# A change to a kernel

A Trainium2 kernel in raw Bass. Each change is traced through the code before it is run; then its result is given, and at the end why.

## The inputs

From the reference program:

~~~python
kernel_name = 'mk_decoder_preln_d2_seqx_r4_c74ec9'
~~~

The reference program's inputs, by name, type and shape:

~~~text
x: float32 [32, 112, 256]
ctx_768: float32 [32, 375, 192]
L0_attn_W_qk: float32 [256, 1024]
L0_attn_b_qk: float32 [1024]
L0_attn_W_v: float32 [256, 512]
L0_attn_b_v: float32 [512]
L0_attn_W_out: float32 [512, 256]
L0_attn_b_out: float32 [256]
L0_attn_ln_gamma: float32 [256]
L0_attn_ln_beta: float32 [256]
L0_xattn_Wq: float32 [256, 256]
L0_xattn_bq: float32 [256]
L0_xattn_Wk: float32 [256, 192]
L0_xattn_bk: float32 [256]
L0_xattn_Wv: float32 [256, 192]
L0_xattn_bv: float32 [256]
L0_xattn_Wo: float32 [256, 256]
L0_xattn_bo: float32 [256]
L0_ffn_gate_w: float32 [256, 8]
L0_ffn_gate_b: float32 [8]
L0_ffn_w1: float32 [8, 256, 1024]
L0_ffn_b1: float32 [8, 1024]
L0_ffn_w2: float32 [8, 1024, 256]
L0_ffn_b2: float32 [8, 256]
L1_attn_ln_g: float32 [256]
L1_attn_ln_b: float32 [256]
L1_attn_W_in: float32 [256, 1152]
L1_attn_b_in: float32 [1152]
L1_attn_W_out: float32 [512, 256]
L1_attn_b_out: float32 [256]
L1_attn_gamma_q: float32 [128]
L1_attn_beta_q: float32 [128]
L1_attn_gamma_k: float32 [128]
L1_attn_beta_k: float32 [128]
L1_xattn_norm_g: float32 [256]
L1_xattn_norm_b: float32 [256]
L1_xattn_tnorm_g: float32 [192]
L1_xattn_tnorm_b: float32 [192]
L1_xattn_Wq: float32 [256, 256]
L1_xattn_bq: float32 [256]
L1_xattn_Wk: float32 [192, 256]
L1_xattn_bk: float32 [256]
L1_xattn_Wv: float32 [192, 256]
L1_xattn_bv: float32 [256]
L1_ffn_router_w: float32 [8, 256]
L1_ffn_w1: float32 [8, 256, 512]
L1_ffn_w2: float32 [8, 512, 256]
~~~

## The kernel

This version passes the check below. Parts that the changes do not touch are left out, as marked.

~~~python
from contextlib import ExitStack
import numpy as np
import concourse.bass as bass
from concourse import mybir
ALU = mybir.AluOpType
ACT = mybir.ActivationFunctionType
F32 = mybir.dt.float32
AX_X = mybir.AxisListType.X
P = 128
EPS = 1e-5
GROUP = 4
ONE = 1
# ... lines 13 to 20 left out
class Chain:
    def __init__(self, eng, sem, before=0, length=None):
        self.eng, self.sem, self.before, self.length, self.n = eng, sem, before, length, 0
    def __call__(self, ins):
        self.n += 1
        ins.then_inc(self.sem, 1)
        self.eng.wait_ge(self.sem, self.before + self.n)
    def close(self):
        assert self.length == self.n, (self.length, self.n)
def decoder(nc, d, out):
    B, T, D = d["x"].shape
    NG = B // GROUP
    GT = GROUP * T
    KD = D // P
    NKV = d["ctx_768"].shape[1]
    DC = d["ctx_768"].shape[2]
    KB = 125
    NJ = NKV // KB
    C1 = DC - P
    XH, XD = 16, D // 16
# ... lines 41 to 44 left out
    E = 8
    SLOTS = 2 * P
    HALVES = (2 * B * T - E) // P + E
    PAIRED = HALVES // 2
    NT = PAIRED + E // 2
    ctx = ExitStack()
    with ctx:
        def sb(name, shape, dt=F32):
            return ctx.enter_context(nc.sbuf_tensor(name, shape, dt))
# ... lines 54 to 70 left out
        psum = ctx.enter_context(nc.psum_tensor("banks", [P, 8, 512], F32))
        bank = [psum[:, i, :] for i in range(8)]
        x = sb("x_res", [T, B, D])
        mv = sb("x_mean_var", [T, B, 2])
        rstd = sb("x_rstd", [T, B])
# ... lines 76 to 109 left out
        def first_stage(name, shape):
            return early.enter_context(nc.sbuf_tensor(name, shape, F32))
# ... lines 112 to 118 left out
        w.bo = first_stage("w_bo", [T, D])
# ... lines 120 to 184 left out
        with nc.Block() as block:
# ... lines 186 to 196 left out
            def _(pool):
# ... lines 198 to 201 left out
                for n in range(2):
                    wt = xa[n]
# ... lines 204 to 206 left out
            def _(dve):
# ... lines 208 to 212 left out
                dve.tensor_tensor(w.bo[:], w.bo[:], bank[0][0:T, 0:D], ALU.add)
# ... lines 214 to 256 left out
        def fold_dve(dve, fold_chain):
# ... lines 258 to 263 left out
            for k in range(KD):
# ... lines 265 to 267 left out
                for wt in (xa[1].wk, xa[1].wv):
                    fold(dve.tensor_scalar(wt[0:n, k, :], wt[0:n, k, :], xa[1].gb[0:n, 4 + k:5 + k], None,
                                           ALU.mult))
            fold.close()
        def bias_rows(pe, n, to, rows_ps):
            for at, bias in ((0, xa[n].bq), (D, xa[n].bk)):
                for m in range(KD):
                    last = pe.matmul(to[0:1, at + m * P:at + (m + 1) * P], bias[:, m:m + 1], ident[:],
                                     start=True, stop=True)
            last.then_inc(rows_ps, 1)
        def rows_by_head(act, by_head, ps, rows_ready):
            for n in range(2):
                turned = ps[0:1, n * D:(n + 1) * D].rearrange("o (p h d) -> o h d p", h=2, d=XD)
                for h in range(2):
                    act.activation(by_head[:, n, h, :].rearrange("o (d p) -> o d p", d=XD), turned[:, h],
                                   ACT.Copy).then_inc(rows_ready, 1)
        def bias_cols(pe, by_head, to, cols_ps):
            for n in range(2):
                for h in range(2):
                    last = pe.matmul(to[:, 2 * n + h:2 * n + h + 1], by_head[:, n, h, :], ident[0:1, 0:1],
                                     start=True, stop=True)
            last.then_inc(cols_ps, 1)
        def bias_by_head(act, n, ps):
            act.activation(xa[n].bq[:], ps[:, 0:2], ACT.Copy, scale=XD ** -0.5)
            act.activation(xa[n].bk[:], ps[:, 2:4], ACT.Copy)
        def weights_by_head(act, n):
            for k in range(2):
                for h in range(2):
                    keys = xa[n].wk[:, k, :].rearrange("c (p h d) -> c h d p", h=2, d=XD)
                    act.activation(xa[n].wkh[:, k, h, :].rearrange("c (d p) -> c d p", d=XD), keys[:, h], ACT.Copy)
                    queries = xa[n].wq[:, k, :].rearrange("c (p h d) -> c h d p", h=2, d=XD)
                    act.activation(xa[n].wqh[:, k, h, :].rearrange("c (d p) -> c d p", d=XD), queries[:, h],
                                   ACT.Copy, scale=XD ** -0.5)
        def mean_var(dve, chain, six, stats, tmp, width):
            chain(dve.tensor_tensor(tmp[:, 0, :], six[:, :, 1], six[:, :, 4], ALU.add))
            chain(dve.tensor_tensor(tmp[:, 1, :], six[:, :, 1], six[:, :, 4], ALU.subtract))
# ... lines 304 to 325 left out
        env.nc, env.d, env.B, env.T, env.D, env.NG, env.GT, env.KD = (
            nc, d, B, T, D, NG, GT, KD)
        env.NKV, env.DC, env.KB, env.NJ, env.C1, env.XH, env.XD, env.AH = (
            NKV, DC, KB, NJ, C1, XH, XD, AH)
        env.AD, env.E, env.bank, env.x, env.mv, env.rstd, env.ident, env.norm_tmp = (
            AD, E, bank, x, mv, rstd, ident, norm_tmp)
        env.stat6, env.scratch, env.w, env.xa, env.sem, env.count, env.start_counts = (
            stat6, scratch, w, xa, sem, count, start_counts)
        env.psum, env.XU, env.SU, env.HALF = psum, XU, SU, HALF
# ... lines 335 to 351 left out
                  gated_attention, lambda e: cross_attention(e, 1), lambda e: experts(e, 1)]
        for stage in stages[:LAST_STAGE]:
            stage(env)
            end_stage()
            if stage is self_attention:
                early.close()
def self_attention(e):
    nc, sem, bank, x, mv, rstd, ident, w = e.nc, e.sem, e.bank, e.x, e.mv, e.rstd, e.ident, e.w
    T, D, B, NG, GT, KD, H, HD = e.T, e.D, e.B, e.NG, e.GT, e.KD, e.AH, e.AD
    UNITS = GROUP * 2
    HU = H // 2
    SCORE, SCW = (bank[0], bank[1]), 256
# ... lines 364 to 372 stand in the diff
        def sb(name, shape):
            return st.enter_context(nc.sbuf_tensor(name, shape, F32))
        y_all = sb("sa_y", [T, B, D])
        y_mv = sb("sa_y_mv", [T, B, 2])
        y_rstd = sb("sa_y_rstd", [T, B])
# ... lines 378 to 384 stand in the diff
        mx = sb("sa_max", [T, 2, HU])
        prob = sb("sa_prob", [T, 2, HU, T])
        probT = sb("sa_probT", [T, 2, HU, T])
        total = sb("sa_total", [T, 2, 2, HU])
        oT = sb("sa_oT", [P, 2, 4, T])
        crows = sb("sa_ctx_rows", [e.KB, CROWS, e.NJ, e.DC])
        count, flag = e.count, sem
        std_asked, std_ready = flag("sa_std_asked"), flag("sa_std_ready")
        pre = flag("sa_pre")
        xn_ready = count("sa_xn_ready")
        xT_ps = count("sa_xT_ps")
        xT_ready = count("sa_xT_ready")
        q_ps, k_ps = count("sa_q_ps"), count("sa_k_ps")
        q_ready, k_ready = count("sa_q_ready"), count("sa_k_ready")
        v_ps = count("sa_v_ps")
        v_act, v_dve = count("sa_v_ready_act"), count("sa_v_ready_dve")
        s_ps = count("sa_scores_ps")
        mx_done = count("sa_max_done")
        shifted = count("sa_shifted")
        exp_done = count("sa_exp_done")
        pT_ps, pT_ready = count("sa_probT_ps"), count("sa_probT_ready")
        pv_ps = count("sa_pv_ps")
        summed, weighed = count("sa_summed"), count("sa_weighed")
        oT_ready = count("sa_oT_ready")
        y_ps, y_done = count("sa_y_ps"), count("sa_y_done")
# ... lines 410 to 421 stand in the diff
            def _(sp):
                for b in range(B):
                    sp.wait_ge(c_read, ONE + least(b - CROWS + 1))
                    rows_of = e.d["ctx_768"][b].rearrange("(j p) c -> p j c", p=e.KB)
                    for at in (slice(0, R16), slice(R16, e.KB)):
# ... lines 427 to 433 stand in the diff
                        pe.wait_ge(v_act if n == 0 else v_dve, ONE + g * 2)
                        for s in range(GROUP):
                            last = pe.transpose(to[:, s * T:(s + 1) * T], xn[:, s, n * P:(n + 1) * P],
                                                ident[0:T, 0:T])
                        last.then_inc(xT_ps, 1)
                    if j in ("q", "k"):
                        wt, done, ready, to = (w.q, q_ps, q_ready, JOB[0]) if j == "q" else \
                                              (w.k, k_ps, k_ready, JOB[1])
                        if n == 0:
                            pe.wait_ge(xT_ready, ONE + g * KD + KD)
# ... lines 444 to 450 stand in the diff
                        if n == 0:
                            pe.wait_ge(q_ready, ONE + g * 4 + 4)
                        elif n == 1:
                            pe.wait_ge(k_ready, ONE + g * 4 + 4)
# ... lines 455 to 464 stand in the diff
                        pe.wait_ge(k_ready, ONE + g * 4 + 4)
                    pe.wait_ge(shifted, ONE + least(g * UNITS + u - 1))
                    for i in range(PAIR):
                        for odd in range(2):
                            at = part * SCW + i * T
                            p0 = HD * odd
                            last = pe.matmul(SCORE[odd][0:T, at:at + T],
                                             qT[p0:p0 + HD, r, PAIR * part + i, s * T:(s + 1) * T],
                                             kT[p0:p0 + HD, r, PAIR * part + i, s * T:(s + 1) * T],
                                             start=True, stop=True)
                    last.then_inc(s_ps, 1)
                def turn_prob(g, u):
                    pe.wait_ge(weighed, ONE + g * UNITS + u + 1)
                    pe.wait_ge(pT_ready, ONE + g * UNITS + u)
# ... lines 479 to 489 stand in the diff
                        for odd in range(2):
                            last = pe.matmul(PV[part][odd * HD:(odd + 1) * HD, i * T:(i + 1) * T],
                                             v[:, r, s, 2 * (PAIR * part + i) + odd, :],
                                             probT[:, u % 2, odd * PAIR + i, :], start=True, stop=True)
                    last.then_inc(pv_ps, 1)
                def project(g, s):
                    pe.wait_ge(oT_ready, ONE + g * UNITS + 2 * s + 2)
                    pe.wait_ge(y_done, ONE + g * GROUP + s)
                    for k in range(4):
# ... lines 499 to 534 stand in the diff
                        act.activation(qT[:, r, n, :], JOB[0][:, 0:GT], ACT.Identity,
                                       bias=w.bq[:, n:n + 1]).then_inc(q_ready, 1)
                    if j == "v" and n % 2 == 0:
                        act.wait_ge(v_ps, ONE + g * GROUP + n + 1)
                        act.wait_ge(pv_ps, ONE + least(g * UNITS - UNITS))
                        act.activation(v[:, r, n, :, 0:HD], JOB[0][0:T, :].rearrange("t (h e) -> t h e", e=HD),
                                       ACT.Copy).then_inc(v_act, 1)
                def exp(g, u):
                    act.wait_ge(shifted, ONE + g * UNITS + u + 1)
                    act.activation(prob[:, u % 2], prob[:, u % 2], ACT.Exp, scale=HD ** -0.5).then_inc(exp_done, 1)
                def copy_probT(g, u):
                    act.wait_ge(pT_ps, ONE + g * UNITS + u + 1)
                    act.wait_ge(pv_ps, ONE + least(g * UNITS + u - 1))
                    act.activation(probT[:, u % 2].rearrange("t a b -> t (a b)"), TURNED[0:T, 0:HU * T],
                                   ACT.Copy).then_inc(pT_ready, 1)
                def copy_oT(g, u):
                    s, part = divmod(u, 2)
                    act.wait_ge(pv_ps, ONE + g * UNITS + u + 1)
# ... lines 553 to 588 stand in the diff
                        dve.tensor_scalar(kT[:, r, n, :], JOB[1][:, 0:GT], w.bk[:, n:n + 1], None,
                                          ALU.add).then_inc(k_ready, 1)
                    if j == "v" and n % 2 == 1:
                        dve.wait_ge(v_ps, ONE + g * GROUP + n + 1)
                        dve.wait_ge(pv_ps, ONE + least(g * UNITS - UNITS))
                        dve.tensor_copy(v[:, r, n, :, 0:HD], JOB[1][0:T, :].rearrange("t (h e) -> t h e", e=HD))\
                           .then_inc(v_dve, 1)
                def shift(g, u):
                    dve.wait_ge(s_ps, ONE + g * UNITS + u + 1)
                    at = u % 2 * SCW
                    sc = psum[0:T, 0:2, at:at + PAIR * T].rearrange("t o (i k) -> t o i k", k=T)
                    m4 = mx[:, u % 2, :].rearrange("t (o i) -> t o i", o=2)
                    dve.tensor_reduce(m4, sc, AX_X, ALU.max).then_inc(mx_done, 1)
                    dve.wait_ge(mx_done, ONE + g * UNITS + u + 1)
                    dve.wait_ge(pT_ps, ONE + least(g * UNITS + u - 1))
                    dve.tensor_tensor(prob[:, u % 2].rearrange("t (o i) k -> t o i k", o=2), sc,
                                      wide(m4.unsqueeze(3), 3, T), ALU.subtract).then_inc(shifted, 1)
                def weigh(g, u):
                    dve.wait_ge(exp_done, ONE + g * UNITS + u + 1)
                    dve.tensor_reduce(total[:, u % 2, 0, :], prob[:, u % 2], AX_X, ALU.add).then_inc(summed, 1)
                    dve.wait_ge(summed, ONE + (g * UNITS + u) * 2 + 1)
                    dve.reciprocal(total[:, u % 2, 1, :], total[:, u % 2, 0, :]).then_inc(summed, 1)
                    dve.wait_ge(summed, ONE + (g * UNITS + u) * 2 + 2)
                    dve.tensor_tensor(prob[:, u % 2], prob[:, u % 2], wide(total[:, u % 2, 1, :].unsqueeze(2), 2, T),
                                      ALU.mult).then_inc(weighed, 1)
                def keep_y(g, s):
                    b = g * GROUP + s
                    dve.wait_ge(y_ps, ONE + b + 1)
                    dve.tensor_tensor(y_all[:, b, :], Y[0:T, 0:D], w.bo[:], ALU.add).then_inc(y_done, 1)
                    dve.wait_ge(y_done, ONE + b + 1)
                    dve.memset(e.scratch[0:T, s % GROUP:s % GROUP + 1], 0.0)
                    dve.bn_stats(y_stat[:, b, :], y_all[:, b, :])
                def context_stats(g, s):
                    dve.wait_ge(c_loaded[s % CROWS], (g * (GROUP // CROWS) + s // CROWS) * 32 + 32)
                    dve.memset(e.scratch[:, s:s + 1], 0.0)
# ... lines 624 to 657 stand in the diff
        factors_ready, moved = flag("sa_factors_ready"), count("sa_moved")
        coef = sb("sa_coef", [T, 3, B])
        HALF = 2.0 ** -0.5
        wide_ready, rows_ps, rows_ready, cols_ps = (
            flag("sa_wide_ready"), flag("sa_rows_ps"), flag("sa_rows_ready"), flag("sa_cols_ps"))
        rows = sb("sa_bias_rows", [1, 2, 2, P])
        e.start_counts()
        with nc.Block() as block:
# ... lines 666 to 675 left out
            def _(act):
                e.make_rstd_act(act, y_std, y_asked, y_tmp)
                act.wait_ge(factors_ready, 1)
                with act.Fori(0, NG) as g:
                    for s in range(GROUP):
                        b = g * GROUP + s
                        one = bass.ds(b, 1)
                        act.activation(y_all[:, b, :], y_all[:, b, :], ACT.Identity, bias=coef[:, 2, one],
# ... lines 684 to 693 left out
            def _(dve):
# ... lines 695 to 698 left out
                chain(dve.scalar_tensor_tensor(out=coef[:, 1, :], in0=mv[:, :, 0], scalar=-HALF, in1=rstd[:],
                                               op0=ALU.mult, op1=ALU.mult))
                chain(dve.tensor_scalar(coef[:, 0, :], rstd[:], HALF, 1.0, ALU.mult, ALU.add))
# ... lines 702 to 704 left out
                with dve.Fori(0, NG) as g:
                    n = 3
                    link = Chain(dve, loop_chain, g * n, n)
                    yg = y_all[:, bass.ds(g * GROUP, GROUP), :]
                    xg = x[:, bass.ds(g * GROUP, GROUP), :]
# ... lines 710 to 716 left out
def context_writer(e, layer, first, n, tag, sb):
    nc, sem, bank, ident, d = e.nc, e.sem, e.bank, e.ident, e.d
    H, HD, KB, NJ, NKV, DC, C1, VH = e.XH, e.XD, e.KB, e.NJ, e.NKV, e.DC, e.C1, e.VH
    D = e.D
# ... lines 721 to 724 left out
    TURNED = 4 if layer == 0 else 2
# ... lines 726 to 728 left out
    ctxT = sb(tag + "ctxT", [P, TURNED, 2, NKV])
# ... lines 730 to 742 left out
    def least(m):
        return max(m, 0)
    def load(sp, i):
        r, b = i % LOADS, first + i
        if layer == 0:
            sp.wait_ge(v2_ps, ONE + least(i - LOADS + 1))
# ... lines 749 to 751 left out
        else:
            sp.wait_ge(cT_ps, ONE + least(2 * (i - LOADS + 1)))
# ... lines 754 to 781 left out
    def turn(pe, i):
        pe.wait_ge(cn_ready, ONE + i + 1)
        for k in range(2):
            pe.wait_ge(cT_ready, ONE + least(2 * i + k - 1))
# ... lines 786 to 789 left out
    def project(pe, i):
# ... lines 791 to 794 left out
        for m in range(2):
            pe.wait_ge(k_low, ONE + least(2 * i + m - 1))
            for k in range(2):
                last = pe.matmul(KEYS[m][:, 0:NKV], a.wkh[:, k, m, :], ctxT[:, i % TURNED, k, :],
                                 start=(k == 0), stop=(k == 1))
            last.then_inc(k_ps, 1)
        for js, to, done, ready in ((range(2), V01[i % 2], v01_ps, v01_ready),
                                    (range(2, NJ), V2[i % 2], v2_ps, v2_ready)):
            pe.wait_ge(ready, ONE + least(i - 1))
            for j in js:
                at = j % 2 * D
                for k in range(2):
                    last = pe.matmul(to[0:KB, at:at + D], ctxT[:, i % TURNED, k, j * KB:(j + 1) * KB],
# ... lines 808 to 820 left out
    def copy_cT(act, i):
        for k in range(2):
            act.wait_ge(cT_ps, ONE + 2 * i + k + 1)
            act.wait_ge(v2_ps, ONE + least(i - 1))
            act.activation(ctxT[:, i % TURNED, k, :], TURN[k][:, 0:NKV], ACT.Copy).then_inc(cT_ready, 1)
    def scalar(act, i):
# ... lines 827 to 842 left out
        act.activation(v[0:KB, i % 2, 0:2, :, 0:HD], V01[i % 2][0:KB, :].rearrange("p (c h e) -> p c h e", c=2, e=HD),
                       ACT.Copy).then_inc(v01_ready, 1)
    def presets(dve):
        dve.memset(v[:], 0.0).then_inc(preset, 1)
        dve.wait_ge(preset, 1)
        dve.memset(v[:, :, :, :, HD:VH], 1.0).then_inc(preset, 1)
# ... lines 849 to 855 left out
    def norm(dve, i):
        r = i % LOADS
        dve.wait_ge(ctx_loaded[r], 32 * (i // LOADS) + 32)
        for j in range(NJ):
            row = (first + i) * NJ + j
            last = dve.tensor_scalar(cnat[:, r, j, 0:DC], cnat[:, r, j, 0:DC], e.cmv[:, row, 0:1],
                                     e.crstd[:, row:row + 1], ALU.subtract, ALU.mult)
        last.then_inc(cn_ready, 1)
    def vector(dve, i):
# ... lines 865 to 870 left out
        for m in range(2):
            dve.wait_ge(k_high, ONE + 2 * i + m + 1)
            dve.scalar_tensor_tensor(halves[:, i % 2, m, 1, 0:NKV], KEYS[m][:, 0:NKV], a.bk[:, m:m + 1],
                                     halves[:, i % 2, m, 0, 0:NKV], ALU.add, ALU.subtract).then_inc(k_low, 1)
# ... lines 875 to 882 left out
def project_context(e):
    nc, sem, bank = e.nc, e.sem, e.bank
    B = e.B
    with ExitStack() as st:
        def sb(name, shape, dt=F32):
            return st.enter_context(nc.sbuf_tensor(name, shape, dt))
# ... lines 889 to 933 left out
def cross_attention(e, layer):
    nc, sem, psum, bank, x, mv, rstd, ident, d = e.nc, e.sem, e.psum, e.bank, e.x, e.mv, e.rstd, e.ident, e.d
    T, D, B, NG, KD, H, HD = e.T, e.D, e.B, e.NG, e.KD, e.XH, e.XD
    KB, NJ, NKV = e.KB, e.NJ, e.NKV
    HU, SU, HALF = e.XU, e.SU, e.HALF
    a = e.xa[layer]
    n_ = f"x{layer}_"
    ST = (bank[4], bank[5])
    PV, JOB = bank[6], bank[7]
    NU = GROUP * SU
    SS = SU * NJ
    VW, VH = P // HU, e.VH
# ... lines 946 to 953 left out
    with ExitStack() as st:
        def sb(name, shape, dt=F32):
            return st.enter_context(nc.sbuf_tensor(n_ + name, shape, dt))
# ... lines 957 to 960 left out
        xn = sb("xn", [T, D])
        xnT = sb("xnT", [P, KD, T])
# ... lines 963 to 974 left out
        if layer == 0:
            oT = sb("oT", [P, KD, T])
# ... lines 977 to 981 left out
        xn_ready, xT_ps, xT_ready = count("xn_ready"), count("xT_ps"), count("xT_ready")
        q_ps, q_ready, q_cut = count("q_ps"), count("q_ready"), count("q_cut")
# ... lines 984 to 987 left out
        oT_ps, oT_ready, y_ps = count("oT_ps"), count("oT_ready"), count("y_ps")
        def since(g, per_group, n):
            return max(g * per_group + n, 0) if type(g) is int else g * per_group + n
        def all_groups(eng, group):
            group(0, True, False)
            with eng.Fori(1, NG - 1) as g:
                group(g, False, False)
            group(NG - 1, False, True)
        e.start_counts()
        with nc.Block() as block:
            @block.sync
            def _(sp):
# ... lines 1000 to 1011 left out
                def load_values(g, s):
# ... lines 1013 to 1015 left out
                    sp.dma_start(v[:, r, 0:VROW],
                                 e.v_rows[bass.ds(b, 1)].rearrange("b p n -> p (b n)")).then_inc(v_loaded[r], 16)
# ... lines 1018 to 1032 left out
                def group(g, is_first, last):
                    for s in range(GROUP):
                        if s < GROUP - 2 or not last:
                            to = (g + (s + 2) // GROUP, (s + 2) % GROUP)
                            store_query(*to)
                            load_keys(*to, 0)
                            load_query(*to)
                            load_keys(*to, 1)
                            load_values(*to)
# ... lines 1042 to 1052 left out
            def _(pe):
                def job(g, s, j):
                    b = g * GROUP + s
                    if j == "xT":
                        pe.wait_ge(xn_ready, ONE + b + 1)
                        pe.wait_ge(q_ready, ONE + b)
# ... lines 1059 to 1065 left out
                    if j == "q":
                        pe.wait_ge(xT_ready, ONE + b + 1)
# ... lines 1068 to 1087 left out
                def exponent(g, i):
# ... lines 1089 to 1094 left out
                    to = ST[i % 2][0:KB, 0:HU * T]
# ... lines 1096 to 1103 left out
                def values(g, u):
                    s, q = divmod(u, SU)
                    if q == 0:
                        pe.wait_ge(v_loaded[s % 2], g * (8 * GROUP) + 16 * (s // 2 + 1))
                    pe.wait_ge(o4_ready, ONE + g * NU + u)
                    pe.wait_ge(exp_done, ONE + g * (NU * NJ) + (u + 1) * NJ)
                    for c in range(NJ):
                        for j in range(HU):
                            at = (c * H + q * HU + j) * VH
                            last = pe.matmul(PV[j * VW:(j + 1) * VW, 0:T], v[0:KB, s % 2, at:at + VW],
                                             probT[:, u % 2, c, j, :], start=(c == 0), stop=(c == NJ - 1))
                    last.then_inc(pv_ps, 1)
                def turn_back(g, s, made_next):
                    pe.wait_ge(o4_ready, ONE + g * NU + SU * (s + 1))
                    if made_next:
                        pe.wait_ge(q_ready, ONE + since(g, GROUP, s + 4))
# ... lines 1120 to 1132 left out
                def project(g, s):
                    pe.wait_ge(oT_ready, ONE + g * GROUP + s + 1)
                    for k in range(KD):
                        last = pe.matmul(JOB[0:T, 0:D], oT[:, k, :], a.wo[:, k, :], start=(k == 0), stop=(k == KD - 1))
                    last.then_inc(y_ps, 1)
                def group(g, is_first, last):
# ... lines 1139 to 1172 left out
            def _(act):
                e.make_rstd_act(act, std_ready, std_asked, e.norm_tmp)
                def copy_xT(g, s):
# ... lines 1176 to 1178 left out
                    act.activation(xnT[:].rearrange("p k t -> p (k t)"), JOB[:, 0:KD * T],
                                   ACT.Copy).then_inc(xT_ready, 1)
                def exp(g, i):
                    u, c = divmod(i, NJ)
                    act.wait_ge(st_ps, ONE + g * (NU * NJ) + i + 1)
                    act.wait_ge(pv_ps, ONE + since(g, NU, u - 1))
                    act.activation(probT[:, u % 2, c].rearrange("k h t -> k (h t)"), ST[i % 2][0:KB, 0:HU * T],
                                   ACT.Exp).then_inc(exp_done, 1)
                def copy_o4(g, u):
# ... lines 1188 to 1190 left out
                    act.activation(o4T[:, s % 2, q, :], PV[:, 0:T], ACT.Copy).then_inc(o4_ready, 1)
                def copy_oT(g, s):
                    act.wait_ge(oT_ps, ONE + g * GROUP + s + 1)
                    act.wait_ge(y_ps, ONE + since(g, GROUP, s))
                    act.activation(oT[:].rearrange("p k t -> p (k t)"), JOB[:, 0:KD * T],
                                   ACT.Copy).then_inc(oT_ready, 1)
                def group(g, is_first, last):
                    for i in range(NU * NJ):
                        u, c = divmod(i, NJ)
                        s, at = divmod(i, SS)
                        exp(g, i)
                        if c == 0 and (u > 1 or not is_first):
                            copy_o4(g, u - 2)
                        j = SLOT.get(at)
                        if j == "xT" and (s < GROUP - 2 or not last):
                            copy_xT(g, s + 2)
                        if j == "oT" and layer == 0 and (s >= 1 or not is_first):
                            copy_oT(g, s - 1)
                    if last:
                        copy_o4(g, NU - 2)
                        copy_o4(g, NU - 1)
                        if layer == 0:
                            copy_oT(g, GROUP - 1)
# ... lines 1214 to 1217 left out
            def _(pool):
# ... lines 1219 to 1223 left out
                def add_post(g, s):
                    b = g * GROUP + s
                    pool.wait_ge(xn_ready, ONE + b + 1)
                    pool.tensor_tensor(x[:, b, :], x[:, b, :], a.post[:], ALU.add).then_inc(x_post, 1)
                def group(g, is_first, last):
                    for u in range(NU):
                        s, q = divmod(u, SU)
                        if u + AHEAD < NU or not last:
                            make_diag(g, u + AHEAD)
                        if q == 1 and (s < GROUP - 2 or not last):
                            add_post(g, s + 2)
# ... lines 1235 to 1248 left out
            def _(dve):
# ... lines 1250 to 1253 left out
                def norm_x(g, s):
                    b = g * GROUP + s
                    dve.wait_ge(xT_ps, ONE + b)
                    dve.tensor_scalar(xn[:], x[:, b, :], mv[:, b, 0:1], rstd[:, bass.ds(b, 1)],
                                      ALU.subtract, ALU.mult).then_inc(xn_ready, 1)
                def split_q(g, s):
# ... lines 1260 to 1262 left out
                    dve.tensor_tensor(q_all[:], JOB[:, 0:KD * T].rearrange("p (m t) -> p m t", t=T),
                                      wide(a.bq[:].unsqueeze(2), 2, T), ALU.add).then_inc(q_ready, 1)
                    dve.wait_ge(q_ready, ONE + b + 1)
# ... lines 1266 to 1269 left out
                    dve.tensor_tensor(q_halves[:, r, :, 1], q_all[:], q_halves[:, r, :, 0], ALU.subtract).then_inc(q_cut, 1)
# ... lines 1271 to 1297 left out
                def group(g, is_first, last):
# ... lines 1299 to 1325 left out
def experts(e, layer):
    nc, sem, bank, x, mv, rstd, ident, d = e.nc, e.sem, e.bank, e.x, e.mv, e.rstd, e.ident, e.d
    T, D, B, NG, GT, KD, E = e.T, e.D, e.B, e.NG, e.GT, e.KD, e.E
# ... lines 1329 to 1333 left out
    SLOTS = e.SLOTS
    NS = SLOTS // P
    NT, PAIRED = e.NT, e.PAIRED
# ... lines 1337 to 1341 left out
    with ExitStack() as st:
        def sb(name, shape, dt=F32):
            return st.enter_context(nc.sbuf_tensor(n_ + name, shape, dt))
# ... lines 1345 to 1353 left out
        xn_ready, xT_ps, xT_ready = count("xn_ready"), count("xT_ps"), count("xT_ready")
# ... lines 1355 to 1358 left out
        with ExitStack() as inner:
            def tmp(name, shape, dt=F32):
                return inner.enter_context(nc.sbuf_tensor(n_ + name, shape, dt))
            xn = tmp("xn", [T, B, D])
# ... lines 1363 to 1380 left out
            own = tmp("own", [1, 2, NT, E])
# ... lines 1382 to 1392 left out
            with nc.Block() as block:
# ... lines 1394 to 1470 left out
                def _(dve):
# ... lines 1472 to 1541 left out
                    to, step = 0, 1
                    while step < E:
# ... lines 1544 to 1546 left out
                        to, step = 1 - to, 2 * step
# ... lines 1548 to 1601 left out
        def tile_sb(name, shape, dt=F32):
            return tiles_done.enter_context(nc.sbuf_tensor(n_ + name, shape, dt))
        x_slots = tile_sb("x_slots", [P, 2, NS, D])
        xT = tile_sb("xT", [P, 2, KD, SLOTS])
# ... lines 1606 to 1810 left out
def gated_attention(e):
    nc, sem, bank, x, mv, rstd, ident, w = e.nc, e.sem, e.bank, e.x, e.mv, e.rstd, e.ident, e.w
    T, D, B, NG, GT, KD = e.T, e.D, e.B, e.NG, e.GT, e.KD
    EE = 512
    NE = EE // P
    with ExitStack() as st:
        def sb(name, shape):
            return st.enter_context(nc.sbuf_tensor("ga_" + name, shape, F32))
# ... lines 1819 to 1823 left out
        xn = sb("xn", [T, GROUP, D])
        xn1 = sb("xn1", [T, GROUP, D])
        xnT = sb("xnT", [P, 2, KD, GT])
# ... lines 1827 to 1833 left out
        xn_ready, xT_ps, xT_ready = count("xn_ready"), count("xT_ps"), count("xT_ready")
# ... lines 1835 to 1837 left out
        v_ps, v_biased, v_ready = count("v_ps"), count("v_biased"), count("v_ready")
# ... lines 1839 to 1841 left out
        def least(n):
            return max(n, 0)
        e.start_counts()
        with nc.Block() as block:
            @block.tensor
            def _(pe):
# ... lines 1848 to 1875 left out
                def scores(g):
                    pe.wait_ge(qk_ready, ONE + g * 2 + 2)
                    for s in range(GROUP):
                        at = slice(s * T, (s + 1) * T)
                        last = pe.matmul(bank[3][0:T, at], kT[:, at], qT[:, at], start=True, stop=True)
                    last.then_inc(a_ps, 1)
# ... lines 1882 to 1892 left out
                def down(g, s, ms):
                    to = bank[s % 3]
# ... lines 1895 to 1899 left out
                def project(g):
                    down(g, 0, range(NE - 1))
                    down(g, 1, range(NE - 1))
                    down(g, 0, [NE - 1]).then_inc(y_ps, 1)
                    down(g, 1, [NE - 1]).then_inc(y_ps, 1)
                    if g + 1 < NG:
                        pe.wait_ge(z_ready, ONE + g + 2)
                    down(g, 2, range(NE)).then_inc(y_ps, 1)
                    pe.wait_ge(y_read, ONE + g * GROUP + 1)
                    down(g, 3, range(NE)).then_inc(y_ps, 1)
# ... lines 1910 to 1984 left out
            def _(dve):
# ... lines 1986 to 1988 left out
                def norm(g):
                    dve.wait_ge(xT_ps, ONE + g * KD)
                    for s in range(GROUP):
                        b = g * GROUP + s
                        dve.tensor_scalar(xn[:, s, :], x[:, b, :], mv[:, b, 0:1], rstd[:, b:b + 1],
                                          ALU.subtract, ALU.mult).then_inc(xn_ready, 1)
# ... lines 1995 to 2075 left out
~~~

## The check

Each version is built for the chip and then run in the instruction-level simulator with its race detector on. The run must end, and the outputs must be finite and agree with the reference within bounds. A version can fail by a data race, a semaphore race, a deadlock, NaN or inf, wrong values, a read of memory that it has not written, or a refusal by the build. The simulator fills memory that was never written with NaN and refuses most reads of bytes that still belong to an earlier tile.

## Change 1, to the kernel above

~~~diff
--- before.py
+++ after.py
@@ -364,9 +364,12 @@
     TURNED, PV, Y = bank[2], (bank[3], bank[6]), bank[7]
     psum, PAIR = e.psum, 2
     JOB = (bank[4], bank[5])
-    PLAN = {1: (("xT", 0), ("xT", 1)),
+    FIRST = (("xT", 0), ("xT", 1), ("q", 0), ("k", 0), ("q", 1), ("k", 1), ("q", 2), ("k", 2), ("q", 3), ("k", 3),
+             ("v", 0), ("v", 1))
+    OWN = {0: ("v", 2), 1: ("v", 3)}
+    NEXT = {0: (("xT", 0),), 1: (("xT", 1),),
             2: (("q", 0), ("k", 0)), 3: (("q", 1), ("k", 1)), 4: (("q", 2), ("k", 2)), 5: (("q", 3), ("k", 3)),
-            6: (("v", 0), ("v", 1)), 7: (("v", 2), ("v", 3))}
+            6: (("v", 0),), 7: (("v", 1),)}
     CROWS = 2
     R16 = e.KB // 16 * 16
     with ExitStack() as st:
@@ -378,7 +381,7 @@
         y_tmp = sb("sa_y_tmp", [T, 3, B])
         y_stat = sb("sa_y_stat", [T, B, 6])
         xn = sb("sa_xn", [T, GROUP, D])
-        xnT = sb("sa_xnT", [P, KD, GT])
+        xnT = sb("sa_xnT", [P, 2, KD, GT])
         qT = sb("sa_qT", [P, 2, 4, GT])
         kT = sb("sa_kT", [P, 2, 4, GT])
         v = sb("sa_v", [T, 2, GROUP, H, HD])
@@ -410,12 +413,11 @@
         c_loaded, c_read = [flag(f"sa_ctx_loaded{r}") for r in range(CROWS)], count("sa_ctx_read")
         def least(n):
             return max(n, 0) if type(n) is int else n
-        def all_groups(eng, group):
-            group(0, 0, True, False)
-            with eng.Fori(0, NG // 2 - 1) as i:
-                group(i * 2 + 1, 1, False, False)
-                group(i * 2 + 2, 0, False, False)
-            group(NG - 1, 1, False, True)
+        def jobs_of(g, u):
+            own = [(g, *OWN[u])] if u in OWN else []
+            return own + ([(g + 1, *j) for j in NEXT[u]] if g + 1 < NG else [])
+        def unit(n):
+            return divmod(n, UNITS)
         e.start_counts()
         with nc.Block() as block:
             @block.sync
@@ -427,7 +429,8 @@
                         sp.dma_start(crows[at, b % CROWS], rows_of[at]).then_inc(c_loaded[b % CROWS], 16)
             @block.tensor
             def _(pe):
-                def job(g, r, j, n):
+                def job(g, j, n):
+                    r = g % 2
                     to = JOB[n % 2]
                     if j == "xT":
                         pe.wait_ge(xn_ready, ONE + g * GROUP + GROUP)
@@ -444,7 +447,7 @@
                         else:
                             pe.wait_ge(ready, ONE + g * 4 + n)
                         for k in range(KD):
-                            last = pe.matmul(to[:, 0:GT], wt[:, k, n * P:(n + 1) * P], xnT[:, k, :],
+                            last = pe.matmul(to[:, 0:GT], wt[:, k, n * P:(n + 1) * P], xnT[:, r, k, :],
                                              start=(k == 0), stop=(k == KD - 1))
                         last.then_inc(done, 1)
                     if j == "v":
@@ -455,10 +458,11 @@
                         else:
                             pe.wait_ge(v_act if n == 2 else v_dve, ONE + g * 2 + 1)
                         for k in range(KD):
-                            last = pe.matmul(to[0:T, :], xnT[:, k, n * T:(n + 1) * T], w.v[:, k, :],
+                            last = pe.matmul(to[0:T, :], xnT[:, r, k, n * T:(n + 1) * T], w.v[:, k, :],
                                              start=(k == 0), stop=(k == KD - 1))
                         last.then_inc(v_ps, 1)
-                def scores(g, r, u):
+                def scores(g, u):
+                    r = g % 2
                     s, part = divmod(u, 2)
                     if u == 0:
                         pe.wait_ge(q_ready, ONE + g * 4 + 4)
@@ -479,11 +483,11 @@
                     for i in range(HU):
                         last = pe.transpose(TURNED[0:T, i * T:(i + 1) * T], prob[:, u % 2, i, :], ident[0:T, 0:T])
                     last.then_inc(pT_ps, 1)
-                def values(g, r, u):
+                def values(g, u):
+                    r = g % 2
                     s, part = divmod(u, 2)
-                    if u == 0:
-                        pe.wait_ge(v_act, ONE + g * 2 + 2)
-                        pe.wait_ge(v_dve, ONE + g * 2 + 2)
+                    if part == 0:
+                        pe.wait_ge(v_dve if s % 2 else v_act, ONE + g * 2 + s // 2 + 1)
                     pe.wait_ge(pT_ready, ONE + g * UNITS + u + 1)
                     pe.wait_ge(oT_ready, ONE + least(g * UNITS + u - 1))
                     for i in range(PAIR):
@@ -499,36 +503,33 @@
                         last = pe.matmul(Y[0:T, 0:D], oT[:, s % 2, k, :], w.o[:, k, :],
                                          start=(k == 0), stop=(k == 3))
                     last.then_inc(y_ps, 1)
-                def group(g, r, is_first, last):
-                    for u in range(UNITS):
-                        first_job, second_job = PLAN.get(u, (None, None)) if not last else (None, None)
-                        turn_prob(g, u)
-                        if u + 1 < UNITS:
-                            scores(g, r, u + 1)
-                        elif not last:
-                            scores(g + 1, 1 - r, 0)
-                        if first_job:
-                            job(g + 1, 1 - r, *first_job)
-                        values(g, r, u)
-                        if second_job:
-                            job(g + 1, 1 - r, *second_job)
-                        if u % 2 == 0 and (u > 0 or not is_first):
-                            project(g, u // 2 - 1)
-                    if last:
-                        project(g, GROUP - 1)
-                for jobs in PLAN.values():
-                    for j in jobs:
-                        job(0, 0, *j)
-                scores(0, 0, 0)
-                all_groups(pe, group)
+                for j in FIRST:
+                    job(0, *j)
+                scores(0, 0)
+                scores(0, 1)
+                for n in range(NG * UNITS):
+                    g, u = unit(n)
+                    jobs = jobs_of(g, u)
+                    turn_prob(g, u)
+                    if n + 2 < NG * UNITS:
+                        scores(*unit(n + 2))
+                    for j in jobs[:1]:
+                        job(*j)
+                    values(g, u)
+                    for j in jobs[1:]:
+                        job(*j)
+                    if u % 2 == 0 and n > 0:
+                        project(*divmod(n // 2 - 1, GROUP))
+                project(NG - 1, GROUP - 1)
             @block.scalar
             def _(act):
                 e.make_rstd_act(act, std_ready, std_asked, e.norm_tmp)
-                def job(g, r, j, n):
+                def job(g, j, n):
+                    r = g % 2
                     if j == "xT":
                         act.wait_ge(xT_ps, ONE + g * KD + n + 1)
-                        act.wait_ge(v_ps, ONE + g * GROUP)
-                        act.activation(xnT[:, n, :], JOB[n][:, 0:GT], ACT.Copy).then_inc(xT_ready, 1)
+                        act.wait_ge(v_ps, ONE + least((g - 1) * GROUP))
+                        act.activation(xnT[:, r, n, :], JOB[n][:, 0:GT], ACT.Copy).then_inc(xT_ready, 1)
                     if j == "q":
                         act.wait_ge(q_ps, ONE + g * 4 + n + 1)
                         act.wait_ge(s_ps, ONE + least(g * UNITS - UNITS))
@@ -553,36 +554,31 @@
                     act.wait_ge(y_ps, ONE + least(g * GROUP + s - 1))
                     act.activation(oT[:, s % 2, PAIR * part:PAIR * (part + 1), :].rearrange("p a b -> p (a b)"),
                                    PV[part][:, 0:PAIR * T], ACT.Copy).then_inc(oT_ready, 1)
-                def group(g, r, is_first, last):
-                    for u in range(UNITS):
-                        copy_probT(g, u)
-                        if u + 1 < UNITS:
-                            exp(g, u + 1)
-                        elif not last:
-                            exp(g + 1, 0)
-                        if u > 0 or not is_first:
-                            copy_oT(g, u - 1)
-                        if not last:
-                            for j in PLAN.get(u, ()):
-                                job(g + 1, 1 - r, *j)
-                    if last:
-                        copy_oT(g, UNITS - 1)
-                for jobs in PLAN.values():
-                    for j in jobs:
-                        job(0, 0, *j)
+                for j in FIRST:
+                    job(0, *j)
                 exp(0, 0)
-                all_groups(act, group)
+                exp(0, 1)
+                for n in range(NG * UNITS):
+                    g, u = unit(n)
+                    copy_probT(g, u)
+                    if n > 0:
+                        copy_oT(*unit(n - 1))
+                    if n + 2 < NG * UNITS:
+                        exp(*unit(n + 2))
+                    for j in jobs_of(g, u):
+                        job(*j)
+                copy_oT(NG - 1, UNITS - 1)
             @block.vector
             def _(dve):
                 chain = Chain(dve, pre)
                 e.make_rstd_dve(dve, chain, std_ready, std_asked, mv, rstd[:], e.norm_tmp, False, e.stat6)
-                def norm(g):
+                def norm(g, s):
                     dve.wait_ge(xT_ps, ONE + g * KD)
-                    for s in range(GROUP):
-                        b = g * GROUP + s
-                        dve.tensor_scalar(xn[:, s, :], x[:, b, :], mv[:, b, 0:1], rstd[:, bass.ds(b, 1)],
-                                          ALU.subtract, ALU.mult).then_inc(xn_ready, 1)
-                def job(g, r, j, n):
+                    b = g * GROUP + s
+                    dve.tensor_scalar(xn[:, s, :], x[:, b, :], mv[:, b, 0:1], rstd[:, b:b + 1],
+                                      ALU.subtract, ALU.mult).then_inc(xn_ready, 1)
+                def job(g, j, n):
+                    r = g % 2
                     if j == "k":
                         dve.wait_ge(k_ps, ONE + g * 4 + n + 1)
                         dve.wait_ge(s_ps, ONE + least(g * UNITS - UNITS))
@@ -624,34 +620,30 @@
                     for j in range(e.NJ):
                         last = dve.bn_stats(e.cstat[:, (g * GROUP + s) * e.NJ + j, :], crows[:, s % CROWS, j, :])
                     last.then_inc(c_read, 1)
-                def group(g, r, is_first, last):
-                    for u in range(UNITS):
-                        if u == 0 and not last:
-                            norm(g + 1)
-                        if u + 1 < UNITS:
-                            shift(g, u + 1)
-                        elif not last:
-                            shift(g + 1, 0)
-                        if u % 2 == 0:
-                            context_stats(g, u // 2)
-                        if u + 1 < UNITS:
-                            weigh(g, u + 1)
-                        elif not last:
-                            weigh(g + 1, 0)
-                        if not last:
-                            for j in PLAN.get(u, ()):
-                                job(g + 1, 1 - r, *j)
-                        if u % 2 == 1 and (u > 1 or not is_first):
-                            keep_y(g, u // 2 - 1)
-                    if last:
-                        keep_y(g, GROUP - 1)
-                norm(0)
-                for jobs in PLAN.values():
-                    for j in jobs:
-                        job(0, 0, *j)
+                for s in range(GROUP):
+                    norm(0, s)
+                for j in FIRST:
+                    job(0, *j)
+                for s in range(GROUP):
+                    norm(1, s)
                 shift(0, 0)
+                shift(0, 1)
                 weigh(0, 0)
-                all_groups(dve, group)
+                for n in range(NG * UNITS):
+                    g, u = unit(n)
+                    if n + 1 < NG * UNITS:
+                        weigh(*unit(n + 1))
+                    if n + 2 < NG * UNITS:
+                        shift(*unit(n + 2))
+                    if u % 2 == 0:
+                        context_stats(g, u // 2)
+                    if 2 <= u < 2 + GROUP and g + 2 < NG:
+                        norm(g + 2, u - 2)
+                    for j in jobs_of(g, u):
+                        job(*j)
+                    if u % 2 == 1 and n > 1:
+                        keep_y(*divmod(n // 2 - 1, GROUP))
+                keep_y(NG - 1, GROUP - 1)
         y_asked, y_std = flag("sa_y_std_asked"), flag("sa_y_std")
         ychain = flag("sa_y_chain")
         loop_chain = flag("sa_fin_chain")
~~~

### Trace

1. The hunks in order, without judgement.
 - Names: `PLAN` becomes `FIRST`, `OWN` and `NEXT`. "v" 2 and 3 of a group move into units 0 and 1 of that same group.
 - `xnT` becomes `[P, 2, KD, GT]`, a second slot in SBUF.
 - `all_groups` (a device loop) becomes `jobs_of` and `unit`; the unit loop is now unrolled Python.
 - PE `job`: `r = g % 2`, and q, k and v read `xnT[:, r, ...]`. It writes banks 4 and 5.
 - PE `scores` and `values`: `r` is derived, and `values` waits per sequence on `v_act` or `v_dve`.
 - PE loop: `scores(0, 0)` and `scores(0, 1)` come first, then `scores(*unit(n + 2))` inside unit n. Banks 0 and 1, `s_ps`, `shifted`.
 - ACT: `xnT` slot writes with a weaker `v_ps` wait, and `exp` runs two units ahead.
 - DVE: `norm(g, s)` is split per sequence and issued earlier. `shift` runs two units ahead, after `weigh(n+1)`. `prob`, `mx`, `total`, `xn`.

2. Do the new `xnT` slots hold? KD is 2 (`xT` has n 0 and 1, banks `JOB[n]`). ACT writes slot g%2 for group g after `v_ps >= ONE + least((g - 1) * GROUP)`. For g=2 that is ONE+4, which means v 0..3 of group 0 are complete, the last readers of slot 0. For g=1 it is ONE+0, and slot 1 has no earlier reader. Group 0's v2 and v3, issued in units 0 and 1, read slot 0 while group 1's transposes go to slot 1. Closed by that wait.

3. Does `xn` survive? It has one slot. Group 1's `norm` waits `xT_ps >= ONE + 2`, both transposes of group 0. In unit 2 of group g, `norm(g+2, 0)` waits `ONE + (g+2)*2`, the transposes of group g+1, which PE issues in units 0 and 1 of group g. The transpose waits `xn_ready >= ONE + g * GROUP + GROUP`; for g+1 those four were issued in units 2..5 of group g-1, or in the preamble for group 1. No cycle and no early overwrite.

4. Job banks. In unit 0, PE issues v2 of g into bank 4 after `v_act >= ONE + g*2 + 1` (v0 copied out). It then runs `values`, then xT 0 of g+1 into bank 4 after `v_act >= ONE + (g+1)*2`, which v2's copy raises. ACT's unit 0 does v2 before xT 0. Unit 1 has the same shape with bank 5 and `v_dve`. q 0 and k 0 wait `xT_ready >= ONE + g*KD + KD`, so both banks are drained. v0 and v1 wait the fourth `q_ready` and `k_ready`. These banks are handed over whole.

5. `values`: sequence 0 waits `v_act` ONE+2g+1 (v0), sequence 1 `v_dve` ONE+2g+1 (v1), sequence 2 `v_act` ONE+2g+2 (v2), sequence 3 `v_dve` ONE+2g+2 (v3). The ternary `v_dve if s % 2 else v_act` matches who copies what. `v` slot reuse waits `pv_ps >= ONE + least(g*8 - 8)`, all of group g-2. Sound.

6. Is there a cycle with two units of look-ahead? Take n=5 of group 0.
 - PE: `turn_prob` waits `weighed` ONE+6, from DVE's n=4 iteration. `scores(7)` waits `shifted` ONE+6, shift of unit 5, from DVE's n=3 iteration.
 - DVE n=5: `weigh(6)` needs `exp(6)`, issued at ACT n=4. `shift(7)` needs `s_ps` ONE+8 from PE n=5, and `pT_ps` ONE+6 from PE's `turn_prob(5)`, issued before it.
 - ACT n=5: `copy_probT(5)`, `copy_oT(4)`, and `exp(7)`, which needs that shift.
 Across the group edge, at n=6 PE issues `scores(1, 0)`, which waits `q_ready` and `k_ready` ONE+8; q3 and k3 are jobs of unit 5. At the end, n=NG*8-2 skips scores, and the last `copy_oT`, `project` and `keep_y` drain. No cycle is found.

7. `prob` has two slots. `shift(n+2)` overwrites the slot of unit n after `pT_ps >= ONE + n + 1`, and `turn_prob(n)` is its last reader. `exp` and `weigh` of unit n precede that through `weighed`. `copy_probT(n)` waits `pv_ps` ONE+n-1, the reader of slot n-2. Closed.

8. `oT`, PV and Y. `values(n)` waits `oT_ready` ONE+n-1, so PV[part] of unit n-2 is drained. The two parts lie in banks 3 and 6, so ACT's copy of unit n-1 is in another bank. `project` for b = n/2-1 waits `oT_ready` ONE+n and `y_done` ONE+b, and `keep_y(b-1)` sits in DVE iteration n-1. Closed.

9. Score banks. `SCORE, SCW = (bank[0], bank[1]), 256`, and `at = part * SCW + i * T`. Both parts live in the same two banks, at columns 0.. and 256... The wait is `pe.wait_ge(shifted, ONE + least(g * UNITS + u - 1))`. For unit m this says shifts through m-2 are done, which protects the bytes only. Is DVE's shift of unit m-1 kept off the banks while PE writes unit m?

10. Before the change: `scores(g, u+1)` followed `turn_prob(g, u)`, whose `weighed >= u+1` comes from `weigh(u)`. That waits for `exp_done` of unit u, and `exp(u)` waits on `shifted` of unit u. So shift u was complete before banks 0 and 1 were written again. The old order gave bank exclusion through the `weighed` wait.

11. After the change, first trip: PE issues `scores(0, 0)`, whose last matmul raises `s_ps` to ONE+1. Next is `scores(0, 1)`, u=1, waiting `shifted >= ONE + 0`, already met; the `u == 0` waits do not apply. Its four matmuls write banks 0 and 1, partitions 0:T, columns 256... DVE's `shift(0, 0)` waits only `s_ps >= ONE + 1`, then `tensor_reduce` and `tensor_tensor` read `psum[0:T, 0:2, 0:PAIR*T]`, the same banks and quadrants. No semaphore lies between that read and those writes.

12. Middle trip, n=5: `scores(7)` follows `turn_prob(5)`, which proves `weighed` ONE+6, `weigh(5)` done. DVE's n=4 order is `weigh(5)`, then `shift(6)`. `shift(6)` starts just as PE is released, and `shifted` ONE+6 is met by shift 5. The write of unit 7 and the read of unit 6 are both in banks 0 and 1, unordered. It repeats for every unit.

13. Do disjoint columns excuse it? The Trainium skill (PSUM page) says any two engines on one bank and 32-partition quadrant at once raise a collision, disjoint columns included, and that guarding must be by bank, not address. Partitions 0:T start in quadrant 0 for both accesses. Raw waits are all there is here, so nothing else adds the ordering.

14. `xnT` grows by one slot; a full SBUF total cannot be formed, as many allocations are left out. The `mv[:, b, 0:1]` and `rstd[:, b:b + 1]` operands are ordinary `[T, 1]` scalars.

15. Weighing: slot reuse, counts and the wait graph close. The two-ahead `scores` loses the bank exclusion that `weighed` gave. It is first met at `scores(0, 1)` against `shift(0, 0)`, near the start of the self-attention loop, with nothing to delay either side. The forecast is a PSUM bank conflict between TensorE writes and VectorE reads of banks 0 and 1. The remaining doubt is whether the check counts same-bank accesses at disjoint columns.

Verdict before the run: it fails with a data race (chance of passing: 17 in 100).

### Result

The version failed with a data race.

~~~text
PsumBankConflict: PSUM bank conflict (core 0): DVE READ(banks) and the earlier PE WRITE(banks) both use PSUM bank 0, partitions 0-31, and nothing orders them: the earlier instruction is PE instruction #41 and engine DVE is only synchronized with PE instructions through #38.
Prior Instruction I-384 :  PE Matmult out=[dt.float32@banks_set+368:[[4096, 112], [1, 112]]] in=[dt.float32@sa_kT_set+1344:[[3584, 64], [1, 112]], dt.float32@sa_qT_set+1344:[[3584, 64], [1, 112]]] start_tensor_calc=True stop_tensor_calc=True tile_size=(64, 128) tile_position=(0, 0) 
Current Instruction I-2816 : DVE TensorReduce wait:S[sa_scores_ps]>=2 out=[dt.float32@sa_max_set:[[8, 112], [1, 4]]] in=[dt.float32@banks_set:[[4096, 112], [512, 2], [112, 2], [1, 112]]] op=AluOpType.max axis=AxisListType.X  update:S[sa_max_done]++1
~~~

## Trying a fix

Step 11 found it. Offset 368 is 256 + 112, so PE #41 belongs to `scores(0, 1)`. The DVE TensorReduce is in `shift(0, 0)`: its wait `S[sa_scores_ps]>=2` proves PE only through #38. Scores for unit m must wait for the shift of unit m-1.

~~~diff
--- before.py
+++ after.py
@@ -468,5 +468,5 @@
                         pe.wait_ge(q_ready, ONE + g * 4 + 4)
                         pe.wait_ge(k_ready, ONE + g * 4 + 4)
-                    pe.wait_ge(shifted, ONE + least(g * UNITS + u - 1))
+                    pe.wait_ge(shifted, ONE + g * UNITS + u)
                     for i in range(PAIR):
                         for odd in range(2):
~~~

`shifted` rises after both reads of a shift, so banks 0 and 1 now alternate between PE and DVE. In unit n, `scores(n + 2)` needs the shift of n+1, which DVE issues at n-1 and which needs scores and `turn_prob` from PE's n-1. No cycle appears, and no space is added. The two-unit look-ahead stays. The remaining risk is a second fault that the early stop hid. Chance of passing: 88 in 100.

The patched version passed the check.

The pass confirms the repair for the simulator; the patched version was not run on a chip. It shows no second fault behind the first. The patch cures the fault: every bank rewrite now waits for the previous shift, while `scores` still stands two units ahead. It gives up PE's writing of unit m's scores beside DVE's shift of unit m-1, which shared banks forbid.

## Why change 1 failed

The rule that decides the case is in the message and in the Trainium skill's PSUM page, which measured TensorE writes against VectorE reads colliding even at disjoint columns. A chip is harmed whenever the two overlap.

The banks and the `shifted` wait are as they were before the change. What protected them then was the `weighed` wait in `turn_prob(g, u)`, which came before `scores` of unit u+1, so shift u had finished.

The trace in hindsight. The forecast was right, by the true cause. Step 11 decided it, naming the very pair in the message; step 10 named the lost `weighed` protection.

Step 12 is false in "It repeats for every unit". At a group edge, `scores` of unit 0 also waits `k_ready, ONE + g * 4 + 4`. DVE issues that k 3 job in its u = 5 iteration, after `shift` of unit 7 of the previous group. So that pair is ordered. Others are too. In group 0, `weigh(0, 0)` comes after `shift(0, 1)`, so `turn_prob(0, 0)` orders `scores` of unit 2. In every group but the last, the xT 0 and xT 1 jobs wait for the copies of v2 and v3. Those copies come after `exp` of unit 2 on ACT and after `shift` of unit 3 on DVE, so `scores` of units 3 and 4 are ordered. The race remains at unit 1 and units 5 to 7 of each group, at unit 2 after group 0, and at units 3 and 4 of the last group. The n=5 example of step 12 is one of them.

Step 15's doubt over disjoint columns is settled: the checker counts them. The failing run stopped too early to test the no-cycle finding of step 6 and the slot checks. The patched version keeps those lines, with one stronger wait, and ran to the end without a deadlock or a race. Step 14 leaves the space total open because allocations are left out; the patched version adds no allocation, and its build passed.

To carry over. When a producer is moved a further unit ahead, list every wait that used to lie between it and the previous unit's reader, and check PSUM exclusion between engines by bank and quadrant, since disjoint columns of one bank give no protection.
